# First phase: node-layer products moved into their own loop through `aggT`, and the last stash save deferred into the first turn of message gathers

A Trainium2 kernel in raw Bass, reviewed for correctness before it was run.

## The reference

~~~python
import numpy as np
import jax
import jax.numpy as jnp
def _softmax(x, axis=-1):
    return jax.nn.softmax(x, axis=axis)
def _gelu(x):
    return jax.nn.gelu(x, approximate=True)
def _silu(x):
    return jax.nn.silu(x)
def _sigmoid(x):
    return jax.nn.sigmoid(x)
def _layernorm(x, axis=-1, eps=1e-05):
    m = jnp.mean(x, axis=axis, keepdims=True)
    v = jnp.var(x, axis=axis, keepdims=True)
    return (x - m) / jnp.sqrt(v + eps)
def _scatter_add(tgt, idx, src, axis=0):
    return tgt.at[idx].add(src)
def _segment_sum(src, seg, n):
    return jax.ops.segment_sum(src, seg, n)
kernel_name = 'mk_gnn_preln_d2_gnn_r8_6f7f41'
def setup_inputs(seed: int=0):
    np.random.seed(seed)
    _w = jnp.asarray
    def _rec_inputs():
        import jax
        import jax.numpy as jnp
        _gk = jax.random.key(seed)
        x = -0.0001006 + 1 * jax.random.normal(jax.random.fold_in(_gk, 1), (6250, 96), jnp.float32)
        _s = jax.random.randint(jax.random.fold_in(_gk, 2), (50000,), 0, 6250, jnp.int32)
        _d = jax.random.randint(jax.random.fold_in(_gk, 3), (50000,), 0, 6250, jnp.int32)
        _loop = jnp.arange(6250, dtype=jnp.int32)
        src = jnp.concatenate([_s, _d, _loop])
        dst = jnp.concatenate([_d, _s, _loop])
        _o = jnp.argsort(dst, stable=True)
        src = src[_o]
        dst = dst[_o]
        edge_attr_4 = 0.000714719 + 1.00021 * jax.random.normal(jax.random.fold_in(_gk, 12), (106250, 4), jnp.float32)
        edge_weight = jax.random.uniform(jax.random.fold_in(_gk, 14), (106250,), jnp.float32, 0.0, 0.999998)
        return (x, src, dst, edge_attr_4, edge_weight)
    x, src, dst, edge_attr_4, edge_weight = _rec_inputs()
    def _L0_gnn_setup():
        import jax, jax.numpy as jnp
        import numpy as np
        EPS = 1e-05
        def _mlp(h, W, b, gamma, beta):
            h = jax.nn.relu(h @ W + b)
            mu = jnp.mean(h, axis=0)
            var = jnp.mean(jnp.square(h - mu), axis=0)
            return gamma * (h - mu) * jax.lax.rsqrt(var + EPS) + beta
        key = jax.random.key(seed)
        ks = jax.random.split(key, 10)
        N, E, C_in, C_out, E_dim = (6250, 100000, 96, 96, 4)
        x = jax.random.normal(ks[0], (N, C_in), dtype=jnp.float32)
        edge_index = jax.random.randint(ks[1], (2, E), 0, N, dtype=jnp.int64)
        edge_attr = jax.random.normal(ks[2], (E, E_dim), dtype=jnp.float32)
        s = lambda fan_in: 1.0 / np.sqrt(fan_in)
        W_node = jax.random.uniform(ks[3], (C_in, C_out), jnp.float32, -s(C_in), s(C_in))
        b_node = jnp.zeros((C_out,), jnp.float32)
        g_node = jnp.ones((C_out,), jnp.float32)
        beta_node = jnp.zeros((C_out,), jnp.float32)
        W_edge = jax.random.uniform(ks[4], (E_dim, C_out), jnp.float32, -s(E_dim), s(E_dim))
        b_edge = jnp.zeros((C_out,), jnp.float32)
        g_edge = jnp.ones((C_out,), jnp.float32)
        beta_edge = jnp.zeros((C_out,), jnp.float32)
        M_in = 2 * C_in + C_out
        W_msg = jax.random.uniform(ks[5], (M_in, C_out), jnp.float32, -s(M_in), s(M_in))
        b_msg = jnp.zeros((C_out,), jnp.float32)
        g_msg = jnp.ones((C_out,), jnp.float32)
        beta_msg = jnp.zeros((C_out,), jnp.float32)
        return dict(x=x, edge_index=edge_index, edge_attr=edge_attr, W_node=W_node, b_node=b_node, g_node=g_node, beta_node=beta_node, W_edge=W_edge, b_edge=b_edge, g_edge=g_edge, beta_edge=beta_edge, W_msg=W_msg, b_msg=b_msg, g_msg=g_msg, beta_msg=beta_msg)
    _L0_gnn_all = _L0_gnn_setup()
    _L0_gnn_in = {k: v for k, v in _L0_gnn_all.items() if k in ('W_node', 'b_node', 'g_node', 'beta_node', 'W_edge', 'b_edge', 'g_edge', 'beta_edge', 'W_msg', 'b_msg', 'g_msg', 'beta_msg')}
    del _L0_gnn_all
    def _L1_gnn_setup():
        import jax, jax.numpy as jnp
        import numpy as np
        N = 6250
        E = 100000
        D = 96
        def gcn_conv(x, row, col, ew, W, b):
            n = x.shape[0]
            h = x @ W
            deg = jax.ops.segment_sum(ew, col, num_segments=n) + 1.0
            dinv = jnp.where(deg > 0, jax.lax.rsqrt(deg), 0.0)
            norm = dinv[row] * ew * dinv[col]
            agg = jax.ops.segment_sum(h[row] * norm[:, None], col, num_segments=n)
            agg = agg + h * (dinv * dinv)[:, None]
            return agg + b
        key = jax.random.key(seed)
        ks = jax.random.split(key, 8)
        x = jax.random.normal(ks[0], (N, D), dtype=jnp.float32)
        edge_index = jax.random.randint(ks[1], (2, E), 0, N, dtype=jnp.int32)
        edge_weight = jax.random.uniform(ks[2], (E,), dtype=jnp.float32)
        batch = jnp.zeros((N,), dtype=jnp.int32)
        s = 1.0 / np.sqrt(D)
        W1 = jax.random.normal(ks[3], (D, D), dtype=jnp.float32) * s
        b1 = jnp.zeros((D,), dtype=jnp.float32)
        W2 = jax.random.normal(ks[4], (D, D), dtype=jnp.float32) * s
        b2 = jnp.zeros((D,), dtype=jnp.float32)
        return {'x': x, 'edge_index': edge_index, 'edge_weight': edge_weight, 'batch': batch, 'W1': W1, 'b1': b1, 'W2': W2, 'b2': b2}
    _L1_gnn_all = _L1_gnn_setup()
    _L1_gnn_in = {k: v for k, v in _L1_gnn_all.items() if k in ('W1', 'b1', 'W2', 'b2')}
    del _L1_gnn_all
    return {'x': x, 'src': src, 'dst': dst, 'edge_attr_4': edge_attr_4, 'edge_weight': edge_weight, 'L0_gnn_W_node': _L0_gnn_in['W_node'], 'L0_gnn_b_node': _L0_gnn_in['b_node'], 'L0_gnn_g_node': _L0_gnn_in['g_node'], 'L0_gnn_beta_node': _L0_gnn_in['beta_node'], 'L0_gnn_W_edge': _L0_gnn_in['W_edge'], 'L0_gnn_b_edge': _L0_gnn_in['b_edge'], 'L0_gnn_g_edge': _L0_gnn_in['g_edge'], 'L0_gnn_beta_edge': _L0_gnn_in['beta_edge'], 'L0_gnn_W_msg': _L0_gnn_in['W_msg'], 'L0_gnn_b_msg': _L0_gnn_in['b_msg'], 'L0_gnn_g_msg': _L0_gnn_in['g_msg'], 'L0_gnn_beta_msg': _L0_gnn_in['beta_msg'], 'L1_gnn_W1': _L1_gnn_in['W1'], 'L1_gnn_b1': _L1_gnn_in['b1'], 'L1_gnn_W2': _L1_gnn_in['W2'], 'L1_gnn_b2': _L1_gnn_in['b2']}
def reference(x, src, dst, edge_attr_4, edge_weight, L0_gnn_W_node, L0_gnn_b_node, L0_gnn_g_node, L0_gnn_beta_node, L0_gnn_W_edge, L0_gnn_b_edge, L0_gnn_g_edge, L0_gnn_beta_edge, L0_gnn_W_msg, L0_gnn_b_msg, L0_gnn_g_msg, L0_gnn_beta_msg, L1_gnn_W1, L1_gnn_b1, L1_gnn_W2, L1_gnn_b2):
    import jax
    import jax.numpy as jnp
    def _L0_gnn_ref(x, edge_index, edge_attr, W_node, b_node, g_node, beta_node, W_edge, b_edge, g_edge, beta_edge, W_msg, b_msg, g_msg, beta_msg):
        import jax, jax.numpy as jnp
        import numpy as np
        EPS = 1e-05
        def _mlp(h, W, b, gamma, beta):
            h = jax.nn.relu(h @ W + b)
            mu = jnp.mean(h, axis=0)
            var = jnp.mean(jnp.square(h - mu), axis=0)
            return gamma * (h - mu) * jax.lax.rsqrt(var + EPS) + beta
        node_feat = _mlp(x, W_node, b_node, g_node, beta_node)
        edge_feat = _mlp(edge_attr, W_edge, b_edge, g_edge, beta_edge)
        row, col = (edge_index[0], edge_index[1])
        message = jnp.concatenate([x[row], x[col], edge_feat], axis=1)
        message = _mlp(message, W_msg, b_msg, g_msg, beta_msg)
        agg = jax.ops.segment_sum(message, col, num_segments=node_feat.shape[0])
        return agg + node_feat
    def _L1_gnn_ref(x, edge_index, edge_weight, batch, W1, b1, W2, b2):
        import jax, jax.numpy as jnp
        import numpy as np
        N = 6250
        E = 100000
        D = 96
        def gcn_conv(x, row, col, ew, W, b):
            n = x.shape[0]
            h = x @ W
            deg = jax.ops.segment_sum(ew, col, num_segments=n) + 1.0
            dinv = jnp.where(deg > 0, jax.lax.rsqrt(deg), 0.0)
            norm = dinv[row] * ew * dinv[col]
            agg = jax.ops.segment_sum(h[row] * norm[:, None], col, num_segments=n)
            agg = agg + h * (dinv * dinv)[:, None]
            return agg + b
        row, col = (edge_index[0], edge_index[1])
        h = jax.nn.relu(gcn_conv(x, row, col, edge_weight, W1, b1))
        h = jax.nn.relu(gcn_conv(h, row, col, edge_weight, W2, b2))
        return h
    edge_index = jnp.stack([src, dst])
    batch0 = jnp.zeros((6250,), jnp.int32)
    h = jnp.maximum(_layernorm(x, axis=-1), 0.0)
    x = x + _L0_gnn_ref(h, edge_index, edge_attr_4, L0_gnn_W_node, L0_gnn_b_node, L0_gnn_g_node, L0_gnn_beta_node, L0_gnn_W_edge, L0_gnn_b_edge, L0_gnn_g_edge, L0_gnn_beta_edge, L0_gnn_W_msg, L0_gnn_b_msg, L0_gnn_g_msg, L0_gnn_beta_msg)
    h = jnp.maximum(_layernorm(x, axis=-1), 0.0)
    x = x + _L1_gnn_ref(h, edge_index, edge_weight, batch0, L1_gnn_W1, L1_gnn_b1, L1_gnn_W2, L1_gnn_b2)
    return x
_drawn_inputs = setup_inputs
def setup_inputs(seed=0):
    import zlib
    import numpy as np
    out = dict(_drawn_inputs(seed))
    spreads = {'L0_gnn_b_node': (0.0, 0.391),
     'L0_gnn_g_node': (1.0, 0.6),
     'L0_gnn_beta_node': (0.0, 0.8),
     'L0_gnn_b_edge': (0.0, 0.1),
     'L0_gnn_g_edge': (1.0, 0.2),
     'L0_gnn_beta_edge': (0.0, 0.1),
     'L0_gnn_b_msg': (0.0, 0.1),
     'L0_gnn_g_msg': (1.0, 0.2),
     'L0_gnn_beta_msg': (0.0, 0.1),
     'L1_gnn_b1': (0.0, 0.8),
     'L1_gnn_b2': (0.0, 0.8)}
    factors = {'edge_weight': 8.0, 'L1_gnn_W1': 3.479, 'L1_gnn_W2': 2.912}
    for name, (base, spread) in spreads.items():
        noise = np.random.default_rng([zlib.crc32(name.encode()), seed]).standard_normal(out[name].shape)
        drawn = base * np.exp(spread * noise) if base else spread * noise
        out[name] = jnp.asarray(drawn.astype(out[name].dtype))
    for name, factor in factors.items():
        out[name] = (out[name] * factor).astype(out[name].dtype)
    return out
~~~

## The kernel before

This version passed the check below.

Parts that the change does not touch are left out, as marked.

~~~python
import numpy as np
import concourse.bass as bass
from concourse import mybir
ALU = mybir.AluOpType
ACT = mybir.ActivationFunctionType
AX = mybir.AxisListType
F32 = mybir.dt.float32
BF16 = mybir.dt.bfloat16
I32 = mybir.dt.int32
ds = bass.ds
N, D, E, DE = 6250, 96, 106250, 4
EPS = 1e-5
P = 128
TQ, QC, RC = 4, 4, 4
QE = TQ * P
NCH = -(-E // (QE * QC * RC)) * RC
NQ = NCH * QC
NT = NQ * TQ
EP = NT * P
NIT = NCH // RC
GC = RC - 1
QR = QC * RC
TR = QR * TQ
CT = QC * TQ
LASTV = E - (NQ - 1) * QE
QB = NQ // 2
NCOL = NT + TR
W = 64
ROUNDS = -(-N // W)
FAR = float(1 << 20)
CLIP = 200.0
NB, NPART = 50, 125
HB = 5
NIB = NB // (2 * HB)
HALVES = ((0, 3), (3, HB))
NPAD = N + W
NS = 3
KS = NS * NS * DE
CREDIT = QR
# ... lines 40 to 43 left out
def allocate(nc, k):
    def sb(name, shape, dt=F32):
        return nc.alloc_sbuf_tensor(name, shape, dt)
# ... lines 47 to 96 left out
    FW = DE * EP // P
# ... lines 98 to 125 left out
    k.bank = [nc.alloc_psum_tensor(f"bank{i}", [P, 512], F32) for i in range(8)]
    k.gather_tab = nc.dram_tensor("gather_tab", [N, D], F32).ap()
    k.stash_tab = nc.dram_tensor("stash_tab", [P, NIT, CT * D], F32).ap()
    k.p2_tab = nc.dram_tensor("p2_tab", [NPAD, NS * D], BF16).ap()
    k.edge_tab = nc.dram_tensor("edge_tab", [NS * DE, EP], BF16).ap()
    k.rel_tab = nc.dram_tensor("rel_tab", [NQ, QE], BF16).ap()
    k.base_tab = nc.dram_tensor("base_tab", [2, QB], F32).ap()
# ... lines 133 to 137 left out
def named(nc, k, *names):
    for n in names:
        if n not in k.sems:
            k.sems[n] = nc.alloc_semaphore(n)
# ... lines 142 to 149 left out
COLUMNS = ("L0_gnn_b_node", "L0_gnn_g_node", "L0_gnn_beta_node", "L0_gnn_b_edge", "L0_gnn_g_edge",
           "L0_gnn_beta_edge", "L0_gnn_g_msg", "L0_gnn_beta_msg")
def col(k, name):
    i = COLUMNS.index(name)
    return k.cols[:, i:i + 1]
# ... lines 155 to 194 left out
def layernorm_map(dve, link, k):
    link(dve.reciprocal(k.rstd[:, :], k.small[:, 3, :]))
    link(dve.scalar_tensor_tensor(k.shift[:, :], k.small[:, 0, :], -0.5, k.rstd[:, :], ALU.mult, ALU.mult))
def tile_of(t, n):
    return t[:, ds(n, 1), :].rearrange("p a d -> p (a d)")
def half_turns(eng, step):
    with eng.Fori(0, NIB - 1) as it:
        for half in range(2):
            step(it * 2 + half, half, True)
    for half in range(2):
        step((NIB - 1) * 2 + half, half, False)
def normal_rows(act, k, g, half, turned, h_done):
    act.wait_ge(turned, nth(g - 2))
    for t in range(HB):
        n = g * HB + t
        ins = act.activation(k.h[:, half, t, :], tile_of(k.xs, n), ACT.Relu,
                             bias=k.shift[:, ds(n, 1)], scale=k.rstd[:, ds(n, 1)])
    ins.then_inc(h_done, 1)
def turn_rows(pe, k, bank, g, half, h_done, hT_done, turned):
    pe.wait_ge(h_done, nth(g))
    pe.wait_ge(hT_done, nth(g - 1))
    for i, (lo, hi) in enumerate(HALVES):
        for t in range(lo, hi):
            ins = pe.transpose(k.bank[bank + i][0:D, (t - lo) * NPART:(t - lo + 1) * NPART], k.h[:, half, t, :],
                               k.ident[0:NPART, 0:NPART])
    ins.then_inc(turned, 1)
def columns_out(dve, k, bank, g, half, turned, products_done, hT_done):
    dve.wait_ge(turned, nth(g))
    dve.wait_ge(products_done, nth(g - 2))
    for i, (lo, hi) in enumerate(HALVES):
        ins = dve.tensor_copy(k.hT[0:D, half, lo:hi, :].rearrange("p t n -> p (t n)"),
                              k.bank[bank + i][0:D, 0:(hi - lo) * NPART])
    ins.then_inc(hT_done, 1)
def tile_of_turn(x, g, t):
    return x[:, :, :].rearrange("p (g t) d -> p g t d", t=HB)[:, ds(g, 1), t, :].rearrange("p a d -> p (a d)")
XL = 5
SB = 4
def first_phase(nc, k, a, ring):
    names = ("cleared", "consts_ready", "sums_cleared", "pool_link", "dve_link", "dst_landed", "src_landed",
             "edge_landed", "early_landed", "weights_landed", "base_ready", "base_stored", "base_back", "span_ready",
             "span_turned", "clipped", "rel_stored", "var_ready", "root_done", "norm_ready", "h_done", "turned",
             "hT_done", "w12_done", "products_done", "copied", "nf_done", "tab_stored0", "tab_stored1", "edge_part", "edge_rest",
             "parts_stored", "stack_ready", "flag_done", "rows_landed_a", "rows_landed_b", "edge_mm", "edge_act", "edge_stat",
             "edge_var", "edge_root", "shift_ready", "shift_done", "w3e_ready", "buffers_ready",
             "p2_part", "p2_rest", "p2_stored0", "p2_stored1", "cols_ready", "stash_turns", "stash_staged")
    sems = named(nc, k, *names)
    (cleared, consts_ready, sums_cleared, pool_link, dve_link, dst_landed, src_landed,
     edge_landed, early_landed, weights_landed, base_ready, base_stored, base_back, span_ready,
     span_turned, clipped, rel_stored, var_ready, root_done, norm_ready, h_done, turned,
     hT_done, w12_done, products_done, copied, nf_done, tab_stored0, tab_stored1, edge_part, edge_rest,
     parts_stored, stack_ready, flag_done, rows_landed_a, rows_landed_b, edge_mm, edge_act, edge_stat,
     edge_var, edge_root, shift_ready, shift_done, w3e_ready, buffers_ready,
     p2_part, p2_rest, p2_stored0, p2_stored1, cols_ready, stash_turns, stash_staged) = sems
    p2_stored = (p2_stored0, p2_stored1)
    x_landed = named(nc, k, *[f"x_landed{i}" for i in range(XL)])
    landed, tab_stored = (rows_landed_a, rows_landed_b), (tab_stored0, tab_stored1)
    message = MessagePass(nc, k, ring)
    stash_landed, k.stash_saved = ({c: nc.alloc_semaphore(f"stash_{name}{c}") for c in range(1, RC)}
                                   for name in ("landed", "saved"))
    NI, CI = NCH // 2, 2
    QI = CI * QC
    FW = DE * EP // P
    room = k.gathered[:, :, :].rearrange("p t d -> p (t d)")
    dst_q = room[0:QB, 0:2 * QE].bitcast(I32).rearrange("p (b e) -> p b e", b=2)
    spans = room[0:QB, 2 * QE:4 * QE].rearrange("p (b e) -> p b e", b=2)
    dst_p = room[:, 4 * QE:4 * QE + NT].bitcast(I32)
    weight_p = room[:, 4 * QE + NT:4 * QE + 2 * NT]
    span_row = k.bank[5][0:1, 0:QB]
    tab = k.gather_tab.rearrange("(p b) d -> p b d", b=NB)
    p2 = k.p2_tab[0:N, :].rearrange("(p b) d -> p b d", b=NB)
    XB = NB // XL
    with nc.Block() as block:
        @block.sync
        def _(sp):
# ... lines 269 to 281 left out
            for dst, src in early:
                sp.dma_start(dst, src).then_inc(early_landed, 16)
            sp.dma_start(k.src_cols[:, :], a["src"]).then_inc(src_landed, 16)
            for b in range(2):
                sp.wait_ge(base_ready, 1)
# ... lines 287 to 297 left out
            for i in range(NS):
                sp.wait_ge(edge_part, i + 1)
                rows = k.edge_tab[i * DE:(i + 1) * DE, :].rearrange("c (w f) -> (c w) f", f=FW)
                sp.dma_start(rows, k.edge_parts[:, i, :]).then_inc(parts_stored, 16)
# ... lines 302 to 304 left out
            with sp.Fori(0, NIB) as it:
                for half in range(2):
                    g = it * 2 + half
                    sp.wait_ge(copied, nth(g))
                    sp.dma_start(tab[:, ds(g * HB, HB), :], k.tables[:, ds(g * HB, HB), 0, :])\
                        .then_inc(tab_stored[half], 16)
# ... lines 311 to 327 left out
        def _(pool):
# ... lines 329 to 344 left out
                link(pool.iota(k.node_of_row[r * W:(r + 1) * W, :], [[0, 1]], 0, 1, allow_small_or_imprecise_dtypes=True))
            for t in (k.ones[:, :],):
                link(pool.memset(t, 1.0))
            for t in (k.sq_sum[:, :], k.aff_lhs[:, :, :], k.aff_node[:, :], k.nfT[D:P, :]):
                link(pool.memset(t, 0.0))
            link(pool.memset(k.nfT[D:D + 1, :], 1.0))
            link(pool.memset(k.aggT[:, :], 0.0))
            pool.sem_inc(sums_cleared, 1)
            for i in range(NS - 1):
                pool.wait_ge(edge_part, i + 1)
                pool.tensor_tensor(k.w_edge[:, :], k.w_edge[:, :], k.w_edge_parts[:, i, :], ALU.subtract)\
                    .then_inc(edge_rest, 1)
                pool.tensor_tensor(k.edge_raw, k.edge_raw, k.edge_parts[:, i, :], ALU.subtract).then_inc(edge_rest, 1)
            pool.wait_ge(edge_rest, 2 * (NS - 1))
            edge_parts(k, pool.tensor_copy, NS - 1).then_inc(edge_part, 1)
            pool.wait_ge(src_landed, 16)
            for s in tab_stored:
                pool.wait_ge(s, 16 * NIB)
            pool.wait_ge(products_done, nth(2 * NIB - 1))
            stash_rows(pool, k, stash_landed, k.stash_saved, stash_staged, stash_turns)
            for c in range(1, RC):
                pool.tensor_copy(k.src_stage[:, c * CT:(c + 1) * CT], k.src_cols[:, c * CT:(c + 1) * CT])\
                    .then_inc(message.staged, 1)
            pool.wait_ge(message.staged, GC)
            message.gpsimd(pool)
        @block.tensor
        def _(pe):
            for s in (turned, w12_done, products_done):
                pe.sem_inc(s, CREDIT)
            pe.wait_ge(consts_ready, 1)
            pe.wait_ge(span_ready, 1)
            pe.transpose(span_row, k.span[:, 0:1], k.ident[0:QB, 0:QB]).then_inc(span_turned, 1)
            pe.wait_ge(early_landed, 16 * (3 + len(COLUMNS)))
            def turn(g, half):
                turn_rows(pe, k, 0, g, half, h_done, hT_done, turned)
            def products(g, half, more):
                if more or half == 0:
                    turn(g + 1, 1 - half)
                pe.wait_ge(hT_done, nth(g))
                pe.wait_ge(copied, nth(g - 1))
                for t in range(HB):
                    ins = pe.matmul(k.bank[2 + t // 2][0:NPART, (t % 2) * 2 * D:(t % 2 + 1) * 2 * D],
                                    k.hT[:, half, t, :], k.w12[:, :], start=True, stop=True)
                ins.then_inc(w12_done, 1)
                pe.wait_ge(nf_done, nth(g - 1))
                for i, (lo, hi) in enumerate(HALVES):
                    ins = pe.matmul(k.bank[6 + i][0:D, 0:(hi - lo) * NPART], k.w_node[:, :],
                                    k.hT[:, half, lo:hi, :].rearrange("p t n -> p (t n)"), start=True, stop=True)
                ins.then_inc(products_done, 1)
            turn(0, 0)
            half_turns(pe, products)
            pe.sem_inc(edge_mm, CREDIT)
            pe.wait_ge(stack_ready, 16 * NS * NS)
            pe.wait_ge(hT_done, nth(2 * NIB - 1))
            pe.wait_ge(copied, nth(2 * NIB - 1))
            with pe.Fori(0, NI) as it:
                for q in range(QI):
                    n = it * QI + q
                    if q % QC == 0:
                        pe.wait_ge(landed[q // QC], it * 16 + 16)
                    pe.wait_ge(edge_act, nth(n - SB))
                    pe.matmul(k.bank[q % SB][0:D, :], k.w_edge_stack[:, :],
                              k.estack[:, q // QC, (q % QC) * QE:(q % QC + 1) * QE], start=True, stop=True)\
                      .then_inc(edge_mm, 1)
            pe.wait_ge(shift_ready, 1)
            pe.matmul(k.bank[2][:, 0:D], k.aff_lhs[:, 0, :], k.w3[0:D, :], start=True, stop=True).then_inc(shift_done, 1)
            pe.wait_ge(w3e_ready, 1)
            pe.wait_ge(flag_done, 1)
            pe.wait_ge(nf_done, nth(2 * NIB - 1))
            message.tensor(pe)
        @block.scalar
        def _(act):
            for s in (h_done, copied):
                act.sem_inc(s, CREDIT)
            act.wait_ge(edge_landed, 32)
            edge_parts(k, act.copy, 0).then_inc(edge_part, 1)
            act.wait_ge(var_ready, 1)
            act.wait_ge(consts_ready, 1)
            act.activation(k.small[:, 3, :], k.small[:, 2, :], ACT.Sqrt, bias=k.eps[0:NPART, :]).then_inc(root_done, 1)
            act.wait_ge(norm_ready, 1)
            def copy_out(g, half, more):
                if more:
                    normal_rows(act, k, g + 2, half, turned, h_done)
                act.wait_ge(w12_done, nth(g))
                for b in range(-(-HB // 2)):
                    tiles = min(2, HB - 2 * b)
                    ins = act.copy(k.tables[:, ds(g * HB + 2 * b, tiles), :, :].rearrange("p a s d -> p (a s d)"),
                                   k.bank[2 + b][0:NPART, 0:tiles * 2 * D])
                ins.then_inc(copied, 1)
            for half in range(2):
                normal_rows(act, k, half, half, turned, h_done)
            half_turns(act, copy_out)
            act.wait_ge(copied, nth(2 * NIB - 1))
            act.wait_ge(parts_stored, 16 * NS)
            for i in range(XL):
# ... lines 440 to 447 left out
            with act.Fori(0, NI) as it:
                for q in range(QI):
# ... lines 450 to 452 left out
                    act.activation(edge_buffer(k, q), k.bank[q % SB][0:D, :], ACT.Relu,
                                   bias=col(k, "L0_gnn_b_edge")).then_inc(edge_act, 1)
            act.wait_ge(edge_var, 1)
            act.activation(k.aff[:, 2:3], k.aff[:, 1:2], ACT.Sqrt, bias=k.eps[0:D, :]).then_inc(edge_root, 1)
# ... lines 457 to 459 left out
        def _(dve):
            link = linker(dve, dve_link)
            message.credit(dve)
            dve.memset(k.hT[D:P, :, :, :], 0.0).then_inc(hT_done, CREDIT)
            dve.wait_ge(dst_landed, 48)
            link(dve.tensor_copy(k.rel_rows[:, :, :], dst_q))
            link(dve.tensor_reduce(k.base_q[:, :], k.rel_rows[:, :, :], AX.X, ALU.min))
            dve.sem_inc(base_ready, 1)
            link(dve.tensor_tensor(k.rel_rows[:, :, :], k.rel_rows[:, :, :],
                                   k.base_q[:, :].unsqueeze(2).broadcast_to([QB, 2, QE]), ALU.subtract))
            link(dve.scalar_tensor_tensor(spans, k.rel_rows[:, :, :], FAR / 2, k.rel_rows[:, :, :], ALU.is_lt, ALU.mult))
            link(dve.tensor_reduce(k.span[:, 0:1], spans, AX.XY, ALU.max))
            dve.sem_inc(span_ready, 1)
            for b in range(NB):
                if b % XB == 0:
                    dve.wait_ge(x_landed[b // XB], 16)
                ins = dve.bn_stats(k.stats[:, b, :], k.xs[:, b, :])
            link(ins)
            layernorm_sums(dve, link, k)
            dve.sem_inc(var_ready, 1)
            dve.wait_ge(root_done, 1)
            layernorm_map(dve, link, k)
            dve.sem_inc(norm_ready, 1)
            dve.sem_inc(nf_done, CREDIT)
            dve.wait_ge(early_landed, 16 * (3 + len(COLUMNS)))
            dve.wait_ge(consts_ready, 1)
            def nodes(g, half, more):
                if more or half == 0:
                    columns_out(dve, k, 0, g + 1, 1 - half, turned, products_done, hT_done)
                dve.wait_ge(products_done, nth(g))
                for i, (lo, hi) in enumerate(HALVES):
                    w = (hi - lo) * NPART
                    ins = dve.tensor_scalar(k.nfT[0:D, ds((g * HB + lo) * NPART, w)], k.bank[6 + i][0:D, 0:w],
                                            col(k, "L0_gnn_b_node"), 0.0, ALU.add, ALU.max)
                ins.then_inc(nf_done, 1)
                dve.wait_ge(nf_done, nth(g))
                for i, (lo, hi) in enumerate(HALVES):
                    dve.bn_stats(tile_of(k.node_stats, g * 2 + i),
                                 k.nfT[0:D, ds((g * HB + lo) * NPART, (hi - lo) * NPART)])
            columns_out(dve, k, 0, 0, 0, turned, products_done, hT_done)
            dve.wait_ge(edge_rest, 2)
            edge_parts(k, dve.tensor_copy, 1).then_inc(edge_part, 1)
            half_turns(dve, nodes)
            for i in range(XL):
                rest = k.tables[:, i * XB:(i + 1) * XB, 1, :]
                for s, at in ((0, 0), (1, 2)):
                    dve.wait_ge(p2_part, NS * i + s + 1)
                    dve.tensor_tensor(rest, rest, p2_piece(k, i % 2)[:, :, at, :], ALU.subtract).then_inc(p2_rest, 1)
            dve.wait_ge(base_back, 16)
            dve.wait_ge(cols_ready, 2)
            link(dve.tensor_tensor(k.rel_cols[:, :, :], k.rel_cols[:, :, :],
                                   k.base_all[:, :].unsqueeze(2).broadcast_to([P, NQ, TQ]), ALU.subtract))
            clip_windows(dve, link, k, clipped)
            dve.wait_ge(span_turned, 1)
            link(dve.tensor_reduce(k.span[0:1, 1:2], span_row, AX.X, ALU.max))
            link(dve.tensor_scalar(k.flag[:, :], k.span[0:1, 1:2], float(W), None, ALU.is_ge))
            dve.sem_inc(flag_done, 1)
            dve.wait_ge(parts_stored, 16 * NS)
            link(dve.memset(k.edgeT[D:P, :, :], 0.0))
            link(dve.memset(k.edgeT[D:D + 1, :, :], 1.0))
            dve.sem_inc(edge_stat, CREDIT)
            with dve.Fori(0, NI) as it:
                for q in range(QI):
                    n = it * QI + q
                    dve.wait_ge(edge_act, nth(n))
                    dve.bn_stats(tile_of(k.edge_stats, n), edge_buffer(k, q)).then_inc(edge_stat, 1)
            dve.wait_ge(edge_stat, nth(NQ - 1))
            link(dve.bn_stats(k.edge_stats[:, NQ - 1, :], edge_buffer(k, NQ - 1)[:, 0:LASTV]))
# ... lines 528 to 531 left out
            affine(dve, link, k, 0, "edge")
            dve.wait_ge(sums_cleared, 1)
            dve.wait_ge(weights_landed, 16 * 7)
            link(dve.tensor_copy(k.aff_lhs[:, 0, D:D + 1], k.aff[:, 5:6]))
# ... lines 536 to 541 left out
    end_phase(nc, sems + x_landed + message.sems)
def load_stack(sp, k, room, chunk):
    return sp.dma_start(k.estack[:, room, :], k.edge_tab[:, ds(chunk * QC * QE, QC * QE)].unsqueeze(0)
                        .broadcast_to([NS, NS * DE, QC * QE]))
# ... lines 546 to 550 left out
def p2_piece(k, i):
    return k.p2_room[:, i, :].rearrange("p (t s d) -> p t s d", t=NB // XL, s=NS)
def gather_tiles(pool, k, c, landed):
    for t in range(c * CT, (c + 1) * CT):
        pool.indirect_dma_start(k.gathered[:, t, :], None, k.gather_tab,
                                bass.IndirectOffsetOnAxis(ap=k.src_stage[:, t:t + 1], axis=0)).then_inc(landed[c], 16)
def stash_place(n):
    return 1 + (n - NIT) % GC
def stash_uses(c):
    return sum(stash_place(n) == c for n in range(NIT))
def stash_rows(pool, k, landed, saved, staged, turns):
    def gather(n, i):
        c = stash_place(i)
        pool.tensor_copy(k.src_stage[:, c * CT:(c + 1) * CT], k.src_cols[:, ds(n * TR, CT)]).then_inc(staged, 1)
        pool.wait_ge(staged, n + 1)
        pool.sem_inc(turns, 1)
        gather_tiles(pool, k, c, landed)
    def save(n, i, times):
        c = stash_place(i)
        pool.wait_ge(landed[c], times * (16 * CT))
        pool.sem_inc(turns, 1)
        pool.dma_start(k.stash_tab[:, ds(n, 1), :].rearrange("p a w -> p (a w)"),
                       k.gathered[:, c * CT:(c + 1) * CT, :].rearrange("p t d -> p (t d)")).then_inc(saved[c], 16)
    for i in range(GC):
        gather(i, i)
        if i >= 1:
            save(i - 1, i - 1, 1)
    with pool.Fori(1, NIT // GC) as it:
        for i in range(GC):
            pool.wait_ge(saved[stash_place(i)], it * 16)
            pool.sem_inc(turns, 1)
            gather(it * GC + i, i)
            save(it * GC + i - 1, (i - 1) % GC, it + 1 if i else it)
    for n in range(NIT - NIT % GC, NIT):
        pool.wait_ge(saved[stash_place(n)], n // GC * 16)
        gather(n, n)
        save(n - 1, n - 1, (n - 1) // GC + 1)
    save(NIT - 1, NIT - 1, (NIT - 1) // GC + 1)
    for c in range(1, RC):
        pool.wait_ge(saved[c], stash_uses(c) * 16)
def gather_rows(pool, k, ring, staged, used, turns, first):
    with pool.Fori(0, NIT) as it:
        for c in range(first, RC):
            pool.wait_ge(staged, it * (RC - first) + c - first + 1)
            pool.wait_ge(used, nth(it * QR + c * QC + QC - 1 - QR))
            pool.sem_inc(turns, 1)
            gather_tiles(pool, k, c, ring)
    for c in range(first, RC):
        pool.wait_ge(ring[c], NIT * 16 * CT)
def stage_first(act, k, staged, first):
    for c in range(first, RC):
        act.copy(k.src_stage[:, c * CT:(c + 1) * CT], k.src_cols[:, c * CT:(c + 1) * CT]).then_inc(staged, 1)
def stage_next(act, k, it, c, ring, staged):
    act.wait_ge(ring[c], it * (16 * CT) + 16 * CT)
    act.copy(k.src_stage[:, c * CT:(c + 1) * CT], k.src_cols[:, ds((it + 1) * TR + c * CT, CT)]).then_inc(staged, 1)
def window_base(eng, k, n):
    return eng.value_load(k.base_int[0:1, ds(n, 1)], min_val=0, max_val=N)
def turns_of_quads(eng, step):
    with eng.Fori(0, NIT - 1) as it:
        step(it, False)
    step(NIT - 1, True)
class MessagePass:
    def __init__(self, nc, k, ring):
        self.k, self.ring = k, ring
        self.sems = named(nc, k, "staged", "turns", "add_done", "edge_product", "edge_relu",
                          "onehotT_done", "onehot_done", "pre_done", "relu_done", "square_done", "seg_done", "sum_done",
                 "rows_landed0", "rows_landed1", "est_landed0", "est_landed1", "p2_landed0", "p2_landed1",
                          "reloaded")
        (self.staged, self.turns, self.add_done, self.edge_product, self.edge_relu, self.onehotT_done,
         self.onehot_done, self.pre_done, self.relu_done, self.square_done, self.seg_done, self.sum_done) = self.sems[0:12]
        self.rows_landed, self.est_landed, self.p2_landed = self.sems[12:14], self.sems[14:16], self.sems[16:18]
        self.reloaded = self.sems[18]
    def gpsimd(self, pool):
        gather_rows(pool, self.k, self.ring, self.staged, self.add_done, self.turns, 1)
    def sync(self, sp):
        k, ring = self.k, self.ring
        with sp.Fori(0, NIT) as it:
            for c in range(RC):
                last = it * QR + (c - 2) * QC + QC - 1
                i = it * RC + c
                sp.wait_ge(self.edge_product, nth(last))
                load_stack(sp, k, c % 2, i).then_inc(self.est_landed[c % 2], 16)
                sp.wait_ge(self.onehotT_done, nth(last))
                sp.dma_start(k.drow[:, c % 2, :], k.rel_tab[ds(i * QC, QC), :].rearrange("q e -> (q e)")
                             .unsqueeze(0).broadcast_to([P, QC * QE])).then_inc(self.rows_landed[c % 2], 16)
                if c == 0:
                    sp.wait_ge(k.stash_saved[stash_place(0)], 16)
                    sp.wait_ge(self.add_done, nth(it * QR + QC - 1 - QR))
                    sp.dma_start(k.gathered[:, 0:CT, :].rearrange("p t d -> p (t d)"),
                                 k.stash_tab[:, ds(it, 1), :].rearrange("p a w -> p (a w)")).then_inc(self.reloaded, 16)
                if c == 1:
                    for s in range(1, RC):
                        sp.wait_ge(k.stash_saved[s], stash_uses(s) * 16)
                bases = [window_base(sp, k, it * QR + c * QC + q) for q in range(QC)]
                sp.wait_ge(self.pre_done, nth(last))
# ... lines 646 to 650 left out
    def tensor(self, pe):
# ... lines 652 to 654 left out
        def edge(it, q):
            it, q = it + q // QR, q % QR
            if q % QC == 0:
                pe.wait_ge(self.est_landed[q // QC % 2], it * (16 * RC // 2) + 16 * (q // QC // 2 + 1))
            pe.wait_ge(self.edge_relu, nth(it * QR + q - 2))
            pe.matmul(k.bank[q % 2][0:D, :], k.w_edge_stack[:, :],
                      k.estack[:, q // QC % 2, (q % QC) * QE:(q % QC + 1) * QE], start=True, stop=True)\
              .then_inc(self.edge_product, 1)
        def message(it, q):
            it, q = it + q // QR, q % QR
            n = it * QR + q
            c = q // QC
            if q % QC == 0:
                pe.wait_ge(self.p2_landed[c % 2], it * (32 * QC * RC // 2) + 32 * QC * (c // 2 + 1))
            pe.wait_ge(self.edge_relu, nth(n))
            pe.wait_ge(self.onehotT_done, nth(n))
            pe.wait_ge(self.add_done, nth(n - 2))
            slot = (c % 2) * QC + q % QC
            for j in range(TQ):
# ... lines 674 to 705 left out
    def scalar(self, act):
# ... lines 707 to 709 left out
        def edge(it, q):
# ... lines 711 to 714 left out
            act.activation(k.edgeT[0:D, q % 2, :], k.bank[q % 2][0:D, :], ACT.Relu,
                           bias=col(k, "L0_gnn_b_edge")).then_inc(self.edge_relu, 1)
        def turn(it, last):
            for q in range(QR):
# ... lines 719 to 721 left out
                if q % QC == 0 and q // QC >= 1:
                    stage_next(act, k, it, q // QC, ring, self.staged)
                act.wait_ge(self.add_done, nth(n))
                act.wait_ge(self.seg_done, nth(n - 2))
                act.activation(k.msg[:, q % 2, :, 0:D], k.pre[:, q % 2, :, :], ACT.Relu).then_inc(self.relu_done, 1)
# ... lines 727 to 734 left out
    def vector(self, dve):
        k, ring = self.k, self.ring
        def targets_by_node(it, q):
# ... lines 738 to 740 left out
            if q % QC == 0:
                dve.wait_ge(self.rows_landed[c % 2], it * (16 * RC // 2) + 16 * (c // 2 + 1))
            dve.wait_ge(self.pre_done, nth(n - 2))
            dve.tensor_scalar(k.onehotT[:, q % 2, :], k.drow[:, c % 2, (q % QC) * QE:(q % QC + 1) * QE],
                              k.node_of_row[:, :], None, ALU.is_equal).then_inc(self.onehotT_done, 1)
        def targets_by_edge(it, q):
            it, q = it + q // QR, q % QR
# ... lines 748 to 762 left out
        def add_rows(it, q):
# ... lines 764 to 767 left out
            elif q % QC == 0:
                dve.wait_ge(ring[q // QC], it * (16 * CT) + 16 * CT)
            dve.wait_ge(self.pre_done, nth(n))
            dve.wait_ge(self.relu_done, nth(n - 2))
            dve.tensor_tensor(k.pre[:, q % 2, :, :], k.gathered[:, q * TQ:(q + 1) * TQ, :],
                              k.bank[2 + q % 2][:, 0:TQ * D].rearrange("p (j d) -> p j d", j=TQ), ALU.add)\
               .then_inc(self.add_done, 1)
        def turn(it, last):
            for q in range(1, QR if last else QR + 1):
# ... lines 777 to 790 left out
def message_pass(nc, k, ring):
# ... lines 792 to 810 left out
    end_phase(nc, message.sems)
def gcn_pass(nc, k, ring, layer=None):
    sems = named(nc, k, "staged", "turns", "onehot_done", "seg_done", "sum_done",
                 "pick_done", "own_link")
    staged, turns, onehot_done, seg_done, sum_done, pick_done, own_link = sems
    with nc.Block() as block:
# ... lines 817 to 826 left out
        def _(pe):
            pe.sem_inc(seg_done, CREDIT)
            with pe.Fori(0, NIT) as it:
                for q in range(QR):
                    n = it * QR + q
                    if q % QC == 0:
                        pe.wait_ge(ring[q // QC], it * (16 * CT) + 16 * CT)
                    pe.wait_ge(onehot_done, nth(n))
                    pe.wait_ge(sum_done, nth(n - 2))
# ... lines 836 to 840 left out
        def _(dve):
# ... lines 842 to 858 left out
            def add_sums(it, q):
# ... lines 860 to 863 left out
                window = k.aggT[0:D, ds(base, W)]
                dve.tensor_tensor(window, window, k.bank[q % 2][0:D, 0:W], ALU.add).then_inc(sum_done, 1)
            with dve.Fori(0, NIT) as it:
                weights(it, 0)
# ... lines 868 to 878 left out
def further_windows(nc, k, ring, run):
    wide = nc.values_load(k.flag[0:1, 0:1], min_val=0, max_val=1)
    with nc.If(wide > 0):
# ... lines 882 to 885 left out
        move_windows(nc, k, -W * (ROUNDS - 1))
def copy_sums(act, k, g, half, read, copied):
    by_tile = k.aggT[:, 0:N].rearrange("k (p b) -> k b p", b=NB)
    act.wait_ge(read, nth(g - 2))
    act.copy(k.sumT[:, half, :, :], by_tile[:, ds(g * HB, HB), :]).then_inc(copied, 1)
def clear_sums(pool, k, copied, cleared):
    pool.wait_ge(copied, nth(2 * NIB - 1))
    pool.memset(k.aggT[0:D, :], 0.0).then_inc(cleared, 1)
    pool.wait_ge(cleared, 1)
def between_phase(nc, k):
# ... lines 896 to 901 left out
    with nc.Block() as block:
# ... lines 903 to 906 left out
        def _(pe):
# ... lines 908 to 927 left out
            table.credit_tensor(pe)
            def step(g, half, more):
                if more or half == 0:
                    table.turn(pe, g + 1, 1 - half)
# ... lines 932 to 935 left out
        def _(act):
# ... lines 937 to 942 left out
            with act.Fori(0, NIB) as it:
                for half in range(2):
                    g = it * 2 + half
                    copy_sums(act, k, g, half, sum_product, sum_copied)
                    act.copy(k.nodeT[:, half, :, :].rearrange("p t n -> p (t n)"),
                             k.nfT[:, ds(g * HB * NPART, HB * NPART)]).then_inc(node_copied, 1)
            act.wait_ge(deg_ready, 1)
            act.activation(k.deg[:, 1, :], k.deg[:, 0, :], ACT.Sqrt)
# ... lines 951 to 957 left out
        def _(dve):
# ... lines 959 to 980 left out
            with dve.Fori(0, NIB) as it:
                for half in range(2):
# ... lines 983 to 986 left out
                    dve.tensor_scalar(k.deg[:, 0:1, ds(g * HB, HB)].rearrange("p a t -> p t a"), got[:, :, D:D + 1],
                                      1.0, None, ALU.add)
                    dve.tensor_tensor(xt, xt, got[:, :, 0:D], ALU.add).then_inc(added, 1)
                    dve.wait_ge(added, nth(g))
                    for t in range(HB):
                        dve.bn_stats(tile_of_turn(k.stats, g, t), tile_of_turn(k.xs, g, t))
            dve.wait_ge(added, nth(2 * NIB - 1))
            link(dve.tensor_scalar(k.deg[:, 2, :], k.deg[:, 0, :], 0.0, None, ALU.is_gt))
            link(dve.tensor_scalar(k.deg[:, 0, :], k.deg[:, 0, :], 1e-30, None, ALU.max))
# ... lines 996 to 1002 left out
            table.credit_vector(dve)
            def step(g, half, more):
                if more or half == 0:
                    table.columns(dve, g + 1, 1 - half)
# ... lines 1007 to 1013 left out
class TableProduct:
# ... lines 1015 to 1023 left out
    def credit_vector(self, dve):
        dve.sem_inc(self.scaled, CREDIT)
        dve.memset(self.k.hT[D:P, :, :, :], 0.0).then_inc(self.hT_done, CREDIT)
    def turn(self, pe, g, half):
        turn_rows(pe, self.k, 4, g, half, self.h_done, self.hT_done, self.turned)
    def products(self, pe, g, half):
        k = self.k
        pe.wait_ge(self.hT_done, nth(g))
        pe.wait_ge(self.scaled, nth(g - 2))
        for t in range(HB):
            ins = pe.matmul(k.bank[6 + half][0:NPART, t * D:(t + 1) * D], k.hT[:, half, t, :],
                            k.w_gcn[:, self.layer, :], start=True, stop=True)
        ins.then_inc(self.products_done, 1)
    def columns(self, dve, g, half):
        columns_out(dve, self.k, 4, g, half, self.turned, self.products_done, self.hT_done)
    def scale(self, dve, g, half):
        k = self.k
        dve.wait_ge(self.products_done, nth(g))
        dve.tensor_tensor(k.tables[:, ds(g * HB, HB), 0, :],
                          k.bank[6 + half][0:NPART, 0:HB * D].rearrange("p (t d) -> p t d", t=HB),
                          by_node(k, g), ALU.mult).then_inc(self.scaled, 1)
    def sync(self, sp):
# ... lines 1046 to 1053 left out
        for s in self.stored:
            sp.wait_ge(s, NIB * 16)
def by_node(k, g):
    return k.dinv[:, ds(g * HB, HB)].unsqueeze(2).broadcast_to([NPART, HB, D])
def turn_sums(pe, k, g, half, copied, read, turned):
    pe.wait_ge(copied, nth(g))
    pe.wait_ge(read, nth(g - 2))
    for t in range(HB):
        ins = pe.transpose(k.bank[half][0:NPART, t * D:(t + 1) * D], k.sumT[0:D, half, t, :], k.ident[0:D, 0:D])
    ins.then_inc(turned, 1)
def mix_rows(dve, k, g, half, turned, spread, mixed):
    u = k.mix_room[:, half, :, :]
    dve.wait_ge(turned, nth(g))
    dve.tensor_tensor(u, k.bank[half][0:NPART, 0:HB * D].rearrange("p (t d) -> p t d", t=HB), by_node(k, g), ALU.mult)\
       .then_inc(spread, 1)
    dve.wait_ge(spread, nth(g))
    dve.tensor_tensor(u, u, k.tables[:, ds(g * HB, HB), 0, :], ALU.add).then_inc(mixed, 1)
def second_table_phase(nc, k):
    sems = named(nc, k, "sum_copied", "sum_turned", "spread", "mixed", "cleared")
    sum_copied, sum_turned, spread, mixed, cleared = sems
    table = TableProduct(nc, k, 1)
    with nc.Block() as block:
# ... lines 1076 to 1079 left out
        def _(pe):
            pe.sem_inc(sum_turned, CREDIT)
            table.credit_tensor(pe)
            def step(g, half, more):
                if more:
                    turn_sums(pe, k, g + 2, half, sum_copied, spread, sum_turned)
# ... lines 1086 to 1171 left out
def gnn_kernel(nc, a, out):
# ... lines 1173 to 1175 left out
    rings = [[nc.alloc_semaphore(f"{name}_landed{c}") for c in range(RC)] for name in ("message", "first", "second")]
# ... lines 1177 to 1196 left out
def kernel(**inputs):
# ... lines 1198 to 1201 left out
    for name, v in laid_out(inputs).items():
        arrays[f"in_{name}"] = v
        args[name] = nc.dram_tensor(f"in_{name}", v.shape, mybir.dt.from_np(v.dtype), kind="ExternalInput").ap()
    out = nc.dram_tensor("out", (N, D), F32, kind="ExternalOutput").ap()
# ... lines 1206 to 1209 left out
~~~

## The change

The table products `w12` should finish sooner, so that the Pool engine can start gathering the stash earlier. The transposed activations are therefore kept in `aggT`, which is idle until the message sums. The node product and its statistics run in a second loop, with alternating bank pairs, and `aggT` is cleared afterwards. At the end of the stash, the first two message chunks are gathered before the last stash row is saved, which hides that row's landing time and its save.

~~~diff
--- before.py
+++ after.py
@@ -232,17 +232,17 @@
 def first_phase(nc, k, a, ring):
     names = ("cleared", "consts_ready", "sums_cleared", "pool_link", "dve_link", "dst_landed", "src_landed",
              "edge_landed", "early_landed", "weights_landed", "base_ready", "base_stored", "base_back", "span_ready",
              "span_turned", "clipped", "rel_stored", "var_ready", "root_done", "norm_ready", "h_done", "turned",
-             "hT_done", "w12_done", "products_done", "copied", "nf_done", "tab_stored0", "tab_stored1", "edge_part", "edge_rest",
+             "hT_done", "w12_done", "hT_kept", "products_done", "copied", "nf_done", "tab_stored0", "tab_stored1", "edge_part", "edge_rest",
              "parts_stored", "stack_ready", "flag_done", "rows_landed_a", "rows_landed_b", "edge_mm", "edge_act", "edge_stat",
              "edge_var", "edge_root", "shift_ready", "shift_done", "w3e_ready", "buffers_ready",
              "p2_part", "p2_rest", "p2_stored0", "p2_stored1", "cols_ready", "stash_turns", "stash_staged")
     sems = named(nc, k, *names)
     (cleared, consts_ready, sums_cleared, pool_link, dve_link, dst_landed, src_landed,
      edge_landed, early_landed, weights_landed, base_ready, base_stored, base_back, span_ready,
      span_turned, clipped, rel_stored, var_ready, root_done, norm_ready, h_done, turned,
-     hT_done, w12_done, products_done, copied, nf_done, tab_stored0, tab_stored1, edge_part, edge_rest,
+     hT_done, w12_done, hT_kept, products_done, copied, nf_done, tab_stored0, tab_stored1, edge_part, edge_rest,
      parts_stored, stack_ready, flag_done, rows_landed_a, rows_landed_b, edge_mm, edge_act, edge_stat,
      edge_var, edge_root, shift_ready, shift_done, w3e_ready, buffers_ready,
      p2_part, p2_rest, p2_stored0, p2_stored1, cols_ready, stash_turns, stash_staged) = sems
     p2_stored = (p2_stored0, p2_stored1)
@@ -359,15 +359,19 @@
             edge_parts(k, pool.tensor_copy, NS - 1).then_inc(edge_part, 1)
             pool.wait_ge(src_landed, 16)
             for s in tab_stored:
                 pool.wait_ge(s, 16 * NIB)
-            pool.wait_ge(products_done, nth(2 * NIB - 1))
-            stash_rows(pool, k, stash_landed, k.stash_saved, stash_staged, stash_turns)
-            for c in range(1, RC):
+            pool.wait_ge(w12_done, nth(2 * NIB - 1))
+            save_last = stash_rows(pool, k, stash_landed, k.stash_saved, stash_staged, stash_turns)
+            for c in range(1, GC):
                 pool.tensor_copy(k.src_stage[:, c * CT:(c + 1) * CT], k.src_cols[:, c * CT:(c + 1) * CT])\
                     .then_inc(message.staged, 1)
-            pool.wait_ge(message.staged, GC)
-            message.gpsimd(pool)
+            pool.wait_ge(message.staged, GC - 1)
+            def rest_of_stash():
+                save_last()
+                pool.tensor_copy(k.src_stage[:, GC * CT:TR], k.src_cols[:, GC * CT:TR]).then_inc(message.staged, 1)
+                pool.wait_ge(message.staged, GC)
+            message.gpsimd(pool, rest_of_stash)
         @block.tensor
         def _(pe):
             for s in (turned, w12_done, products_done):
                 pe.sem_inc(s, CREDIT)
@@ -385,18 +389,22 @@
                 for t in range(HB):
                     ins = pe.matmul(k.bank[2 + t // 2][0:NPART, (t % 2) * 2 * D:(t % 2 + 1) * 2 * D],
                                     k.hT[:, half, t, :], k.w12[:, :], start=True, stop=True)
                 ins.then_inc(w12_done, 1)
-                pe.wait_ge(nf_done, nth(g - 1))
-                for i, (lo, hi) in enumerate(HALVES):
-                    ins = pe.matmul(k.bank[6 + i][0:D, 0:(hi - lo) * NPART], k.w_node[:, :],
-                                    k.hT[:, half, lo:hi, :].rearrange("p t n -> p (t n)"), start=True, stop=True)
-                ins.then_inc(products_done, 1)
             turn(0, 0)
             half_turns(pe, products)
+            pe.wait_ge(hT_kept, nth(2 * NIB - 1))
+            with pe.Fori(0, NIB) as it:
+                for half in range(2):
+                    g = it * 2 + half
+                    pe.wait_ge(nf_done, nth(g - 2))
+                    for i, (lo, hi) in enumerate(HALVES):
+                        ins = pe.matmul(k.bank[(0, 6)[half] + i][0:D, 0:(hi - lo) * NPART], k.w_node[:, :],
+                                        k.aggT[:, ds((g * HB + lo) * NPART, (hi - lo) * NPART)], start=True, stop=True)
+                    ins.then_inc(products_done, 1)
             pe.sem_inc(edge_mm, CREDIT)
             pe.wait_ge(stack_ready, 16 * NS * NS)
-            pe.wait_ge(hT_done, nth(2 * NIB - 1))
+            pe.wait_ge(nf_done, nth(2 * NIB - 1))
             pe.wait_ge(copied, nth(2 * NIB - 1))
             with pe.Fori(0, NI) as it:
                 for q in range(QI):
                     n = it * QI + q
@@ -479,28 +487,40 @@
             dve.sem_inc(var_ready, 1)
             dve.wait_ge(root_done, 1)
             layernorm_map(dve, link, k)
             dve.sem_inc(norm_ready, 1)
-            dve.sem_inc(nf_done, CREDIT)
+            for s in (nf_done, hT_kept):
+                dve.sem_inc(s, CREDIT)
             dve.wait_ge(early_landed, 16 * (3 + len(COLUMNS)))
             dve.wait_ge(consts_ready, 1)
-            def nodes(g, half, more):
-                if more or half == 0:
-                    columns_out(dve, k, 0, g + 1, 1 - half, turned, products_done, hT_done)
-                dve.wait_ge(products_done, nth(g))
-                for i, (lo, hi) in enumerate(HALVES):
-                    w = (hi - lo) * NPART
-                    ins = dve.tensor_scalar(k.nfT[0:D, ds((g * HB + lo) * NPART, w)], k.bank[6 + i][0:D, 0:w],
-                                            col(k, "L0_gnn_b_node"), 0.0, ALU.add, ALU.max)
-                ins.then_inc(nf_done, 1)
-                dve.wait_ge(nf_done, nth(g))
-                for i, (lo, hi) in enumerate(HALVES):
-                    dve.bn_stats(tile_of(k.node_stats, g * 2 + i),
-                                 k.nfT[0:D, ds((g * HB + lo) * NPART, (hi - lo) * NPART)])
-            columns_out(dve, k, 0, 0, 0, turned, products_done, hT_done)
+            def columns(g, half):
+                columns_out(dve, k, 0, g, half, turned, w12_done, hT_done)
+                dve.wait_ge(hT_done, nth(g))
+                dve.tensor_copy(k.aggT[0:D, ds(g * HB * NPART, HB * NPART)],
+                                k.hT[0:D, half, :, :].rearrange("p t n -> p (t n)")).then_inc(hT_kept, 1)
+            dve.wait_ge(sums_cleared, 1)
+            columns(0, 0)
             dve.wait_ge(edge_rest, 2)
             edge_parts(k, dve.tensor_copy, 1).then_inc(edge_part, 1)
-            half_turns(dve, nodes)
+            columns(1, 1)
+            with dve.Fori(1, NIB) as it:
+                for half in range(2):
+                    columns(it * 2 + half, half)
+            with dve.Fori(0, NIB) as it:
+                for half in range(2):
+                    g = it * 2 + half
+                    dve.wait_ge(products_done, nth(g))
+                    for i, (lo, hi) in enumerate(HALVES):
+                        w = (hi - lo) * NPART
+                        ins = dve.tensor_scalar(k.nfT[0:D, ds((g * HB + lo) * NPART, w)],
+                                                k.bank[(0, 6)[half] + i][0:D, 0:w],
+                                                col(k, "L0_gnn_b_node"), 0.0, ALU.add, ALU.max)
+                    ins.then_inc(nf_done, 1)
+                    dve.wait_ge(nf_done, nth(g))
+                    for i, (lo, hi) in enumerate(HALVES):
+                        dve.bn_stats(tile_of(k.node_stats, g * 2 + i),
+                                     k.nfT[0:D, ds((g * HB + lo) * NPART, (hi - lo) * NPART)])
+            link(dve.memset(k.aggT[0:D, :], 0.0))
             for i in range(XL):
                 rest = k.tables[:, i * XB:(i + 1) * XB, 1, :]
                 for s, at in ((0, 0), (1, 2)):
                     dve.wait_ge(p2_part, NS * i + s + 1)
@@ -584,18 +604,28 @@
     for n in range(NIT - NIT % GC, NIT):
         pool.wait_ge(saved[stash_place(n)], n // GC * 16)
         gather(n, n)
         save(n - 1, n - 1, (n - 1) // GC + 1)
-    save(NIT - 1, NIT - 1, (NIT - 1) // GC + 1)
-    for c in range(1, RC):
+    for c in range(1, GC):
         pool.wait_ge(saved[c], stash_uses(c) * 16)
-def gather_rows(pool, k, ring, staged, used, turns, first):
-    with pool.Fori(0, NIT) as it:
+    def save_last():
+        save(NIT - 1, NIT - 1, (NIT - 1) // GC + 1)
+        pool.wait_ge(saved[GC], stash_uses(GC) * 16)
+    return save_last
+def gather_rows(pool, k, ring, staged, used, turns, first, before_last=None):
+    def chunk(it, c):
+        pool.wait_ge(staged, it * (RC - first) + c - first + 1)
+        pool.wait_ge(used, nth(it * QR + c * QC + QC - 1 - QR))
+        pool.sem_inc(turns, 1)
+        gather_tiles(pool, k, c, ring)
+    if before_last:
         for c in range(first, RC):
-            pool.wait_ge(staged, it * (RC - first) + c - first + 1)
-            pool.wait_ge(used, nth(it * QR + c * QC + QC - 1 - QR))
-            pool.sem_inc(turns, 1)
-            gather_tiles(pool, k, c, ring)
+            if c == RC - 1:
+                before_last()
+            chunk(0, c)
+    with pool.Fori(1 if before_last else 0, NIT) as it:
+        for c in range(first, RC):
+            chunk(it, c)
     for c in range(first, RC):
         pool.wait_ge(ring[c], NIT * 16 * CT)
 def stage_first(act, k, staged, first):
     for c in range(first, RC):
@@ -619,10 +649,10 @@
         (self.staged, self.turns, self.add_done, self.edge_product, self.edge_relu, self.onehotT_done,
          self.onehot_done, self.pre_done, self.relu_done, self.square_done, self.seg_done, self.sum_done) = self.sems[0:12]
         self.rows_landed, self.est_landed, self.p2_landed = self.sems[12:14], self.sems[14:16], self.sems[16:18]
         self.reloaded = self.sems[18]
-    def gpsimd(self, pool):
-        gather_rows(pool, self.k, self.ring, self.staged, self.add_done, self.turns, 1)
+    def gpsimd(self, pool, before_last=None):
+        gather_rows(pool, self.k, self.ring, self.staged, self.add_done, self.turns, 1, before_last)
     def sync(self, sp):
         k, ring = self.k, self.ring
         with sp.Fori(0, NIT) as it:
             for c in range(RC):
~~~

## The check

The check is the build for the chip, then a run in the instruction-level simulator with its race detector on. The run must end, and the outputs must be finite and agree with the reference within bounds. The ways it can end:

A. it passes
B. a data race: two accesses to the same memory (SBUF, PSUM or DRAM) that nothing orders, a PSUM bank conflict among them
C. a semaphore race: a wait that different increments can meet, or an increment or clear that is not ordered with a wait and can change what the wait sees
D. deadlock or hang: instructions wait on each other for ever, whether the build finds the cycle, the simulator stops, or the run times out
E. NaN or inf turns up in an output or on the way
F. wrong values: finite, but they differ from the reference by more than the check allows
G. a read of memory that was never written or still holds another tile's data, or an access out of bounds
H. the build refuses the kernel: no space, an operand or instruction that the hardware rules do not allow, or a check of the builder such as low-precision accumulation
I. the chip stops the program with an error

## The review, before the run

Constants: NIT = 13, GC = 3, RC = 4, CT = 16, NIB = 5 (ten half turns), CREDIT = 16. From its uses, `nth(g)` is taken as g + 17.

**`message.staged`, the least trusted place.** Two engines increment it. Pool's first staging copies should give counts 1, 2 and 3. ScalarE's `stage_next` should give 4 onwards, each after `act.wait_ge(ring[c], it * (16 * CT) + 16 * CT)`.

Before the change, Pool passed `wait_ge(message.staged, GC)` before it issued any message gather. `ring[1]` could therefore not reach 256 until all three Pool increments had happened, and ScalarE's first increment was ordered behind them.

Now Pool increments twice, waits for 2, and issues `chunk(0, 1)` and `chunk(0, 2)`. Only then does `rest_of_stash` save, copy `src_stage[:, GC * CT:TR]`, increment, and wait for 3.

Once the 16 gathers of chunk 1 land, `ring[1]` = 256. ScalarE at q = 4 of turn 0 may then copy the next indices and increment `staged`.

Possible orderings against Pool's third increment:
- `add_done` for q ≤ 3 needs only the reloaded chunk 0, and that needs only `stash_saved[3] >= 16`.
- SP's wait for `stash_saved[3] >= 80` at c == 1 may hold PE back through the p2 loads. That wait is met by the save's DMA, not by Pool's later copy.
- `ring[3]` is first needed at q = 12.
- The three hidden lines at the head of `scalar` are probably the binding of `k, ring` and the credits.

No path is found. `staged >= 3` can be met by Pool, Pool, Pool or by Pool, Pool, ScalarE. In the second case the chunk 3 gather may read `src_stage` before Pool's copy is complete. The Trainium skill's "GPSIMD Engine Reference" says that consecutive Pool instructions are not a barrier between Q7 cores, so program order is no rescue.

**Stash counts.** Places for n = 0..12 are 3, 1, 2, …, 3, so the uses are 4, 4 and 5. The last row sits in place 3 = GC. Places 1 and 2 are waited for at 64 before reuse, and place 3 at 80 inside `save_last`. `chunk(0, c)` needs `add_done` 8, 12 and 16, all covered by credit. Ring totals remain 13·256. No deadlock: the save does not depend on message progress.

**`hT`.** `columns_out` now waits `w12_done` nth(g-2), the only PE reader left. The DVE copy into `aggT` follows `wait_ge(hT_done, nth(g))`, and DVE's own `wait_ge(hT_done, nth(g + 1))`, on a later DVE copy, covers it before the next overwrite of that half. Safe.

**Pool's `w12_done` wait.** It replaces `products_done` before `gathered` is overwritten. The early DVE reads of `room` are ordered through `hT_done`. If `hT` shared storage with `gathered` (the allocation is hidden), the DVE copy for g = 9 would be unordered with the gathers, since only `hT_kept` covers it. This is a secondary data-race risk.

**`aggT`.** Pool's zeroing is ordered by `sums_cleared` before the first copy. PE starts after `hT_kept` nth(9) = 26, that is 16 + 10. The final DVE clear follows `products_done` nth(9), so PE has finished reading. Columns reach 6250, below NPAD. Rows from D up are still zero, provided `aggT` has as many partitions as `w_node`. The column order matches the old `hT` order.

**Banks.** Banks 0/1 are last read by `columns_out(9)`, before `hT_kept` 26. Banks 6/7 have no earlier user in sight. Reuse waits `nf_done` nth(g-2). The edge matmuls then wait for all of `nf_done` and `copied`, which covers banks 0 to 3. Each output is at most 375 fp32 columns, within one bank.

**Loop order.** PE's turn g+1 needs `hT_done` g. DVE's columns g+1 need `turned` g+1 and `w12_done` g-1. There is no cycle. `edge_rest` and `edge_part` keep their order.

**Build.** PE now takes a register-offset moving operand from `aggT`. No other visible PE instruction does this, so a small doubt remains.

**Numerics.** The same fp32 values go through one more copy. Safe.

Chances: A 13%, B 16%, C 60%, D 2%, E 1%, F 2%, G 1%, H 4%, I 1%.

Forecast: C.

## The result

The version failed with a data race.

~~~text
RaceCondition: Single-core race (core 0)
WRITE(gathered) without proper synchronization with prior op READ(gathered) which is DVE instruction #95, but this WRITE is only synchronized with DVE instructions through #94. The current op is SDMA packets on SWDGE queue 0 (qPoolDynamic) engines 0,1,2,3,4,5,6,7,8,9,10,11,12,13,14,15 (#9 on engine 0).
Prior Instruction I-3530 : DVE TensorCopy out=[dt.float32@aggT_set:R[DVE_tmp_3539][[6314, 96], [1, 625]]] in=[dt.float32@gathered_set+5519:[[6144, 96], [1, 625]]]  update:S[hT_kept]++1
Current Instruction I-758 :  PL DMACopy out=[dt.float32@gathered_set+5472:[[6144, 128], [1, 96]]] in=[dt.float32@gather_tab_set:[[96, 6250], [1, 96]], dt.int32@src_stage_set+57:[[64, 128], [1, 1]], R[Pool_last_index_756]] queue=qPoolDynamic mode=Copy oob_is_err=True cce_op=AluOpType.bypass single_packet=False ant_dge_precooked=False  update:S[stash_landed3]+=16
~~~

## The repair

A later version passed the same check. Against the failing version:

~~~diff
--- before.py
+++ after.py
@@ -355,27 +355,29 @@
                 pool.tensor_tensor(k.w_edge[:, :], k.w_edge[:, :], k.w_edge_parts[:, i, :], ALU.subtract)\
                     .then_inc(edge_rest, 1)
                 pool.tensor_tensor(k.edge_raw, k.edge_raw, k.edge_parts[:, i, :], ALU.subtract).then_inc(edge_rest, 1)
             pool.wait_ge(edge_rest, 2 * (NS - 1))
             edge_parts(k, pool.tensor_copy, NS - 1).then_inc(edge_part, 1)
             pool.wait_ge(src_landed, 16)
             for s in tab_stored:
                 pool.wait_ge(s, 16 * NIB)
             pool.wait_ge(w12_done, nth(2 * NIB - 1))
+            pool.wait_ge(hT_kept, nth(2 * NIB - 1))
             save_last = stash_rows(pool, k, stash_landed, k.stash_saved, stash_staged, stash_turns)
             for c in range(1, GC):
                 pool.tensor_copy(k.src_stage[:, c * CT:(c + 1) * CT], k.src_cols[:, c * CT:(c + 1) * CT])\
-                    .then_inc(message.staged, 1)
-            pool.wait_ge(message.staged, GC - 1)
+                    .then_inc(stash_staged, 1)
+            pool.wait_ge(stash_staged, NIT + GC - 1)
+            pool.sem_inc(message.staged, GC)
             def rest_of_stash():
                 save_last()
-                pool.tensor_copy(k.src_stage[:, GC * CT:TR], k.src_cols[:, GC * CT:TR]).then_inc(message.staged, 1)
-                pool.wait_ge(message.staged, GC)
+                pool.tensor_copy(k.src_stage[:, GC * CT:TR], k.src_cols[:, GC * CT:TR]).then_inc(stash_staged, 1)
+                pool.wait_ge(stash_staged, NIT + GC)
             message.gpsimd(pool, rest_of_stash)
         @block.tensor
         def _(pe):
             for s in (turned, w12_done, products_done):
                 pe.sem_inc(s, CREDIT)
             pe.wait_ge(consts_ready, 1)
             pe.wait_ge(span_ready, 1)
             pe.transpose(span_row, k.span[:, 0:1], k.ident[0:QB, 0:QB]).then_inc(span_turned, 1)
             pe.wait_ge(early_landed, 16 * (3 + len(COLUMNS)))
~~~

## Which parts matter

Each of these was run through the same check:

- only the part of the repair at lines 364 to 364 (from `save_last = stash_rows(pool, k, stash_landed, k.stash_saved, stash_sta`) of the failing version: failed with a semaphore race ("SemaphoreRace: Pool (I-1278) waits for semaphore $170 staged >= 3, which can be met by Activation (I-3107) (incremented it to 3) and also by Pool (I-1275) (incremented it to 4): on hardware the wait may pass after either.")
- only the part of the repair at lines 367 to 372 (from `.then_inc(message.staged, 1)`) of the failing version: failed with a data race, as before

## Why

**What overlaps.** The message names the earlier access as a DVE read of `gathered_set+5519:[[6144, 96], [1, 625]]` that writes `aggT` and increments `hT_kept`. In the code that is the new copy from `k.hT[0:D, half, :, :]` into `k.aggT`. So `hT` lies in the storage of `gathered`. One half is HB · NPART = 625 columns, and 5519 + 625 = 6144, the end of the row. The half being read is therefore half 1.

The later access is a Pool gather at offset 5472 = 57 · 96, tile 57, with `src_stage` column 57. Tiles 48 to 63 are chunk 3, which agrees with `stash_landed3`. Tile 57 covers columns 5472 to 5567, so it shares 49 columns, 5519 to 5567, with half 1. `stash_place(0)` = 1 + (0 − 13) mod 3 = 3, so the very first stash gather goes into chunk 3.

**What is ordered and what is not.** In `columns`, DVE runs `columns_out`, which increments `hT_done`, then waits for it, then copies `hT` to `aggT` and increments `hT_kept`. PE's matmuls with `k.w12` wait for `hT_done` and `copied`, not for `hT_kept`.

Pool enters `stash_rows` after `pool.wait_ge(w12_done, nth(2 * NIB - 1))`, that is g = 9. The chain back is `w12_done` for g = 9, then `hT_done` for g = 9, then the last copy of `columns_out`. After a semaphore wait, the next DVE instruction is the `aggT` copy for g = 9, on half 1. This fits "only synchronized with DVE instructions through #94" against the read #95.

The copy for g = 8 reads half 0 and precedes `columns_out` of g = 9 on DVE, so that chain covers it. The `tab_stored` waits do not help either: they lead through `copied` to the same `w12_done`.

Before the change PE was the only reader of `hT`. The node matmuls of g = 9 were its last readers, and Pool waited for their `products_done`. The change added a DVE reader and gave Pool a wait that does not count it.

**The repair.** `pool.wait_ge(hT_kept, nth(2 * NIB - 1))` waits on the increment carried by the reading instruction itself, so it cures this race. The run with only the other part failed with the data race as before, which shows that this line is needed.

The staging lines cure a second, separate fault. With only the `hT_kept` line, the run failed with a semaphore race: `staged >= 3` "can be met by Activation (I-3107) (incremented it to 3) and also by Pool (I-1275) (incremented it to 4)". In the failing version Pool issued chunks 1 and 2 after two increments, so ScalarE's `stage_next` could add its own before Pool's third.

The repair counts Pool's copies on `stash_staged`: 13 + 2 = 15 is `NIT + GC - 1`, and 16 is `NIT + GC`. It gives `message.staged` its 3 in one `sem_inc` before any message gather. ScalarE's first increment needs `ring[1]`, hence a message gather, so it now always follows. This too is a cure. It has nothing to do with the first failure, but the check does not pass without it.

**Not settled.** The allocation of `hT` and the body of `nth` are left out. The overlap rests on the addresses in the message. The runs do not show whether any wrong value would have come out.

## On a chip

It could do harm: a gather landing first would put `gather_tab` rows into the `hT` columns that DVE is still copying, and the node features of the last group would be wrong without an error, since the Trainium skill's "Trainium Architecture — The Big Picture" calls unsynchronised access to the same memory a real hazard. By the code, Pool first waits for a table store that follows the same `w12` products, which probably gives the DVE copy time to finish, so the harm would depend on timing; no chip run is shown.

## The review in hindsight

The review named the cause and chose another letter. It wrote "the DVE copy for g = 9 would be unordered with the gathers, since only `hT_kept` covers it", and then ranked it "a secondary data-race risk" because it left open whether `hT` shares storage with `gathered`.

The printed code offered strong evidence on that point. The old `pool.wait_ge(products_done, nth(2 * NIB - 1))` came after the `tab_stored` waits, which already imply the `w12` products. What it mainly added was an order after the node matmuls, whose SBUF operands are `hT` and `w_node`. `stash_rows` writes only `src_stage`, `gathered` and DRAM, so that wait had little purpose unless one of those operands lay in a buffer that the stash overwrites.

The forecast fault in `message.staged` was real. The run with only the `hT_kept` line failed on exactly that `staged >= 3`, with ScalarE and Pool as the two incrementers. It lies later in Pool's order, behind `stash_rows`, so it was not the first failure.

## What to carry to other kernels

When a change gives a buffer a new reader on another engine, find every later writer of the same storage and make sure that its waits cover the new reader, for instance by counting the reader's own increment. Before replacing a wait, ask what it added beyond the waits around it: one that looks needless may guard storage shared under two names. When a gate that once kept two engines' increments of one semaphore apart is split, check again that one engine's counts all come before the other's. After finding one fault, put the suspects in execution order, since the earliest is likely to be reported first.
